# A change to a kernel

A Trainium2 kernel in raw Bass. Each change is traced through the code before it is run; then its result is given, and at the end why.

## The inputs

From the reference program:

~~~python
kernel_name = 'mk_hybrid_d1_jaxref_r8_50ffb7'
~~~

The reference program's inputs, by name, type and shape:

~~~text
L0_attn_a_x: float32 [16, 256, 128]
L0_attn_a_Wq: float32 [128, 128]
L0_attn_a_Wk: float32 [128, 128]
L0_attn_a_Wv: float32 [128, 128]
L0_attn_a_Wo: float32 [128, 128]
L0_attn_a_bo: float32 [128]
L0_attn_a_rel_emb: float32 [32, 16]
L0_attn_b_Wq: float32 [128, 1024]
L0_attn_b_Wkv: float32 [128, 2048]
L0_attn_b_Wout: float32 [1024, 128]
L0_attn_b_bout: float32 [128]
L0_ffn_gate_w: float32 [16, 128]
L0_ffn_Wg: float32 [16, 256, 128]
L0_ffn_Wu: float32 [16, 256, 128]
L0_ffn_Wd: float32 [16, 128, 256]
L0_ffn_Ws_g: float32 [256, 128]
L0_ffn_Ws_u: float32 [256, 128]
L0_ffn_Ws_d: float32 [128, 256]
~~~

## The kernel

This version passes the check below. Parts that the changes do not touch are left out, as marked.

~~~python
import math
from contextlib import ExitStack, contextmanager
import numpy as np
import concourse.bass as bass
from concourse import mybir
F32 = mybir.dt.float32
F32R = mybir.dt.float32r
BF16 = mybir.dt.bfloat16
ALU = mybir.AluOpType
ACT = mybir.ActivationFunctionType
AX = mybir.AxisListType
NB = 16
N = 256
D = 128
NH = 2
# ... lines 16 to 19 left out
def semaphores(nc, tag, names):
    held = {n: nc.alloc_semaphore(tag + n) for n in names.split()}
    yield held
    nc.clear_and_free_semaphores(list(held.values()))
    nc.all_engine_barrier()
def need(eng, sem, value):
    if isinstance(value, int) and value <= 0:
        return
    eng.wait_ge(sem, value)
def values(eng, *terms):
    return [t if isinstance(t, int) else eng.snap(t) for t in terms]
def stats_tiles(nc, dve, chain, x, b, stat, mv, gate):
    for half in range(NH):
# ... lines 33 to 35 left out
    for half in range(NH):
        last = nc.vector.bn_aggr(mv[:, half, :], stat[:, half, :])
# ... lines 38 to 44 left out
    for half in range(NH):
        last = nc.vector.tensor_scalar(xn[:, half, :], x[:, 2 * b + half, :], mv[:, half, 0:1],
                                       rstd[:, 1, half:half + 1], ALU.subtract, ALU.mult)
# ... lines 48 to 58 left out
def causal_attention(nc, ctx, x, ident, x_in, wq, wk, wv, wo, bo, rel_emb, buckets):
# ... lines 60 to 66 left out
    def sb(name, shape, dt=F32):
        return ctx.enter_context(nc.sbuf_tensor("a_" + name, shape, dt))
    def bank(name):
        return ctx.enter_context(nc.psum_tensor("a_" + name, [128, 512], F32))
    w_in = sb("w_in", [128, 4, D])
    w_hi, w_lo = sb("w_hi", [128, 3, D], F32R), sb("w_lo", [128, 3, D], F32R)
    bo_all = sb("bo_all", [128, D])
    rel = sb("rel", [64, H])
    hot = sb("hot", [64, 384])
# ... lines 76 to 79 left out
    xn = sb("xn", [128, NH, D])
    xt_hi, xt_lo = sb("xt_hi", [128, N], F32R), sb("xt_lo", [128, N], F32R)
# ... lines 82 to 96 left out
    S, PT = [bank("S0"), bank("S1")], [bank("PT0"), bank("PT1")]
# ... lines 98 to 101 left out
    s = ctx.enter_context(semaphores(nc, "a_", names))
# ... lines 103 to 119 left out
    def _(sp):
        for n, w in enumerate((wq, wk, wv, wo)):
            sp.dma_start(w_in[:, n, :], w).then_inc(s["w_loaded"], 16)
# ... lines 123 to 125 left out
        sp.dma_start(hot[0:33, :], buckets).then_inc(s["hot_loaded"], 16)
        sp.dma_start(x[:, 2:NT, :], x_tiles[:, 2:NT, :]).then_inc(s["x_loaded"], 16)
        sp.dma_start(bo_all[:, :], bo.rearrange("(a d) -> a d", a=1).broadcast_to([128, D])).then_inc(s["bo_loaded"], 16)
# ... lines 129 to 135 left out
        def pack(b, par):
# ... lines 137 to 141 left out
            for side in range(2):
                for m, count in RUNS[side]:
                    src = bass.AP(tensor=parts, offset=((par * 2 + side) * 128 * 3 + DH * PARTS[m][side]) * N,
# ... lines 145 to 152 left out
    def _(pool):
# ... lines 154 to 165 left out
        def prep(b):
# ... lines 167 to 172 left out
            nc.gpsimd.tensor_tensor(x[:, bass.ds(2 * b, 2), :], x[:, bass.ds(2 * b, 2), :],
                                    bo_all[:, :].rearrange("p (a d) -> p a d", a=1).broadcast_to([128, NH, D]),
# ... lines 175 to 183 left out
    def _(pe):
# ... lines 185 to 187 left out
        nc.tensor.matmul(M[0:H, 0:384], rel[0:33, :], hot[0:33, :], start=True, stop=True).then_inc(s["dist_done"], 1)
        def transpose_x(b):
# ... lines 190 to 193 left out
            for half in range(NH):
                last = nc.tensor.transpose(M[:, 128 * half:128 * half + 128], xn[:, half, :], ident[:, :])
            last.then_inc(s["xt"], 1)
        def project(b):
            pe.wait_ge(s["w_split"], 2)
            pe.wait_ge(s["xtl"], b + 1)
            need(pe, s["rs"], b)
            for side in range(2):
                out = QK[:, N * side:N * side + N]
                nc.tensor.matmul(out, w_hi[:, side, :], xt_hi[:, :], start=True, stop=False)
                nc.tensor.matmul(out, w_hi[:, side, :], xt_lo[:, :], start=False, stop=False)
                last = nc.tensor.matmul(out, w_lo[:, side, :], xt_hi[:, :], start=False, stop=True)
            last.then_inc(s["qk"], 1)
            for half in range(NH):
                out, cols = M[:, D * half:D * half + D], slice(128 * half, 128 * half + 128)
                nc.tensor.matmul(out, xt_hi[:, cols], w_hi[:, 2, :], start=True, stop=False)
                nc.tensor.matmul(out, xt_lo[:, cols], w_hi[:, 2, :], start=False, stop=False)
                last = nc.tensor.matmul(out, xt_hi[:, cols], w_lo[:, 2, :], start=False, stop=True)
# ... lines 212 to 219 left out
        def transpose_p(b, h):
# ... lines 221 to 230 left out
            for c in range(3):
                last = nc.tensor.transpose(PT[h % 2][:, TB[c]:TB[c] + 128], prob[h % 4][:, 128 * c:128 * c + 128],
                                           ident[:, :])
# ... lines 234 to 247 left out
        def turn_o(b, j):
            pe.wait_ge(s["ots"], GROUPS * b + j + 1)
            need(pe, s["o"], GROUPS * b + j)
            for half in range(NH):
                last = nc.tensor.transpose(ON[:, 128 * half:128 * half + 128], o_t[:, 128 * half:128 * half + 128],
                                           ident[:, :])
            last.then_inc(s["on"], 1)
        def turn_back(b, free_of):
            pe.wait_ge(s["o"], GROUPS * (b + 1))
            need(pe, s["vs"], free_of)
            for half in range(NH):
                last = nc.tensor.transpose(M[:, 128 * half:128 * half + 128], o[:, half, :], ident[:, :])
            last.then_inc(s["of"], 1)
        def project_out(b):
            pe.wait_ge(s["ofs"], b + 1)
            for half in range(NH):
                last = nc.tensor.matmul(M[:, D * half:D * half + D], of_t[:, 128 * half:128 * half + 128],
                                        w_in[:, 3, :], start=True, stop=True)
# ... lines 266 to 291 left out
    def _(act):
        def prep_a(b):
            act.wait_ge(s["xt"], b + 1)
            need(act, s["v"], b)
            nc.scalar.copy(xt_hi[:, :], M[:, 0:N]).then_inc(s["xth"], 1)
        def prep_b(b):
            act.wait_ge(s["qk"], b + 1)
            need(act, s["kept"], 96 * b)
            nc.scalar.copy(part[0][:, :], QK[:, :]).then_inc(s["q1"], 1)
        def prep_c(b, par):
# ... lines 302 to 305 left out
            nc.scalar.copy(v_pad[par][:, :, :, 0:DH],
                           M[:, 0:NH * D].rearrange("p (t h r) -> p t h r", t=NH, r=DH)).then_inc(s["vs"], 1)
        def prep_d(b):
            act.wait_ge(s["rs"], b + 1)
            nc.scalar.copy(part[1][:, :], rest[:, :]).then_inc(s["q2"], 1)
# ... lines 311 to 315 left out
        def copy_p(b, h):
# ... lines 317 to 321 left out
            nc.scalar.copy(prob_t[h % 8][:, :], PT[h % 2][:, 0:384]).then_inc(s["pta"], 1)
        def copy_o(b, j):
            act.wait_ge(s["ot"], GROUPS * b + j + 1)
            need(act, s["on"], GROUPS * b + j)
            nc.scalar.copy(o_t[:, :], OT[:, 0:N]).then_inc(s["ots"], 1)
# ... lines 327 to 330 left out
        def iteration(b, par, attend, prep):
            for step in range(H if attend else 12):
# ... lines 333 to 349 left out
                if step == 9 and real(b - 1):
                    act.wait_ge(s["of"], b)
                    nc.scalar.copy(of_t[:, :], M[:, 0:N]).then_inc(s["ofs"], 1)
        stepper(act, iteration)
    @blk.vector
    def _(dve):
        dve.wait_ge(s["w_loaded"], 64)
        nc.vector.tensor_copy(w_hi[:, :, :], w_in[:, 0:3, :]).then_inc(s["w_split"], 1)
        dve.wait_ge(s["w_split"], 1)
        nc.vector.tensor_tensor(w_lo[:, :, :], w_in[:, 0:3, :], w_hi[:, :, :].bitcast(F32), ALU.subtract).then_inc(s["w_split"], 1)
# ... lines 360 to 367 left out
        def prep_n(b):
            dve.wait_ge(s["rstd"], b + 1)
            need(dve, s["xt"], b)
            norm_tiles(nc, x, b, mv, rstd, xn).then_inc(s["xn_r"], 1)
        def prep_b(b):
            dve.wait_ge(s["xth"], b + 1)
            nc.vector.tensor_tensor(xt_lo[:, :], M[:, 0:N], xt_hi[:, :].bitcast(F32), ALU.subtract).then_inc(s["xtl"], 1)
# ... lines 375 to 378 left out
        def copy_and_bias(b, h, cb, ch, attend, copy):
# ... lines 380 to 382 left out
            if copy:
# ... lines 384 to 415 left out
        def iteration(b, par, attend, prep):
            for step in range(H if attend else 12):
# ... lines 418 to 431 left out
                if step == 11 and real(b - 1):
                    dve.wait_ge(s["wo"], b)
                    dve.wait_ge(s["xb"], b)
                    tiles = bass.ds(2 * (b - 1), 2)
# ... lines 436 to 439 left out
    for it in range(lead):
# ... lines 441 to 444 left out
    for it in range(count, count + depth):
        iteration(it, it % 2)
def within(b, count):
    return not isinstance(b, int) or 0 <= b < count
def expert_choice_ffn(nc, tag, x, ident, gate_w, wg, wu, wd, ws_g, ws_u, ws_d, slots):
    E, F, CAP = 16, 256, 32
    FT = F // 128
    EC = E * CAP
    JE = 128 // CAP
    NJ = E // JE
    BG = 128 // E
    NG = NB // BG
    with ExitStack() as ctx:
        def sb(name, shape, dt=F32):
            return ctx.enter_context(nc.sbuf_tensor(tag + name, shape, dt))
# ... lines 460 to 462 left out
        slot = sb("slot", [128, CAP])
        xn_all = sb("xn_all", [128, NT, D])
        with ExitStack() as sub:
            normalise_and_share(nc, tag + "s_", sub, x, ident, gate_w, ws_g, ws_u, ws_d, slots, logits, xn_all, slot,
                                E, F, FT, CAP)
        with ExitStack() as sub:
            route(nc, tag + "r_", sub, ident, logits, weight, place, E, CAP, BG, NG)
        with ExitStack() as mid:
            eo_all = mid.enter_context(nc.sbuf_tensor(tag + "eo_all", [128, NB, NJ, D], F32))
            with ExitStack() as sub:
                xg_hi = sub.enter_context(nc.sbuf_tensor(tag + "xg_hi", [128, E, NB, CAP], F32R))
                xg_lo = sub.enter_context(nc.sbuf_tensor(tag + "xg_lo", [128, E, NB, CAP], F32R))
                with ExitStack() as inner:
                    gather(nc, tag + "g_", inner, xn_all, place, slot, xg_hi, xg_lo, E, CAP)
                with ExitStack() as inner:
                    experts(nc, tag + "e_", inner, xg_hi, xg_lo, wg, wu, wd, eo_all, E, F, FT, CAP)
            with ExitStack() as sub:
                combine(nc, tag + "c_", sub, x, ident, place, weight, slot, eo_all, E, CAP, NJ)
def normalise_and_share(nc, tag, ctx, x, ident, gate_w, ws_g, ws_u, ws_d, slots, logits, xn_all, slot, E, F, FT, CAP):
    sb = lambda name, shape, dt=F32: ctx.enter_context(nc.sbuf_tensor(tag + name, shape, dt))
    bank = lambda name: ctx.enter_context(nc.psum_tensor(tag + name, [128, 512], F32))
    C = 2 * F + E
    w_in, w_hi, w_lo = sb("w_in", [128, C]), sb("w_hi", [128, C], F32R), sb("w_lo", [128, C], F32R)
    w_down = sb("w_down", [128, FT, D])
    consts, gate = sb("consts", [128, 2]), sb("gate", [128, 1])
    stat, mv, rstd = sb("stat", [128, NH, 6]), sb("mv", [128, 2, NH, 2]), sb("rstd", [128, 2, 2, NH])
    xn = [sb(f"xn{u}", [128, NH, D]) for u in range(2)]
    xt_hi = [sb(f"xt_hi{u}", [128, N], F32R) for u in range(2)]
    xt_lo = [sb(f"xt_lo{u}", [128, N], F32R) for u in range(2)]
    act_g = [sb(f"act_g{u}", [128, FT, N]) for u in range(2)]
    hid = [sb(f"hid{u}", [128, FT, N]) for u in range(2)]
    XT, G, U = ([bank(n + str(u)) for u in range(2)] for n in ("XT", "G", "U"))
    L, Y = bank("L"), bank("Y")
    names = "w_loaded d_loaded split ready mv veps rstd prep xn kept xt xth xtl gu lg lgc gel hid y xadd"
    s = ctx.enter_context(semaphores(nc, tag, names))
    blk = ctx.enter_context(nc.Block())
    DEPTH, LEAD = 4, 6
    @blk.sync
    def _(sp):
        for src, at in ((ws_g, 0), (ws_u, F), (gate_w, 2 * F)):
            sp.dma_start(w_in[:, at:at + src.shape[1]], src).then_inc(s["w_loaded"], 16)
        sp.dma_start(slot[:, :], slots.rearrange("(a c) -> a c", a=1).broadcast_to([128, CAP])).then_inc(s["d_loaded"], 16)
        sp.dma_start(w_down[:, :, :], ws_d.rearrange("(t p) d -> p t d", p=128)).then_inc(s["d_loaded"], 16)
    @blk.gpsimd
    def _(pool):
# ... lines 508 to 510 left out
        def iteration(it, par):
            if within(it, NB):
                pool.wait_ge(s["mv"], it + 1)
                need(pool, s["xn"], it - 1)
                rstd_tiles(nc, pool, mv[:, par], consts, rstd[:, par], s["veps"], it + 1).then_inc(s["rstd"], 1)
            b = it - 1
            if within(b, NB):
                pool.wait_ge(s["xn"], b + 1)
                nc.gpsimd.tensor_copy(xn_all[:, bass.ds(2 * b, NH), :], xn[1 - par][:, :, :]).then_inc(s["kept"], 1)
        pipelined(pool, iteration, NB, DEPTH, LEAD)
        pool.wait_ge(s["kept"], NB)
    @blk.vector
    def _(dve):
        dve.wait_ge(s["w_loaded"], 48)
        dve.wait_ge(s["split"], 1)
        nc.vector.tensor_tensor(w_lo[:, :], w_in[:, :], w_hi[:, :].bitcast(F32), ALU.subtract).then_inc(s["split"], 1)
        def iteration(it, par):
            b = it - 2
            if within(b, NB):
                dve.wait_ge(s["xth"], b + 1)
                need(dve, s["lg"], b - 1)
                nc.vector.tensor_tensor(xt_lo[par][:, :], XT[par][:, 0:N], xt_hi[par][:, :].bitcast(F32),
                                        ALU.subtract).then_inc(s["xtl"], 1)
            b = it - 4
            if within(b, NB):
                dve.wait_ge(s["y"], b + 1)
                nc.vector.tensor_tensor(x[:, bass.ds(2 * b, NH), :], x[:, bass.ds(2 * b, NH), :],
                                        Y[:, 0:N].rearrange("p (t d) -> p t d", t=NH), ALU.add).then_inc(s["xadd"], 1)
            b = it - 3
            if within(b, NB):
                dve.wait_ge(s["gel"], b + 1)
                need(dve, s["y"], b - 1)
                nc.vector.tensor_tensor(hid[1 - par][:, :, :], act_g[1 - par][:, :, :],
                                        U[1 - par][:, :].rearrange("p (t s) -> p t s", t=FT), ALU.mult).then_inc(s["hid"], 1)
            b = it - 1
            if within(b, NB):
                dve.wait_ge(s["rstd"], b + 1)
                need(dve, s["xt"], b - 1)
                need(dve, s["kept"], b - 1)
                norm_tiles(nc, x, b, mv[:, 1 - par], rstd[:, 1 - par], xn[1 - par]).then_inc(s["xn"], 1)
            if within(it, NB):
                chain = Chain(dve, s["prep"], 3, it)
                stats_tiles(nc, dve, chain, x, it, stat, mv[:, par], gate).then_inc(s["mv"], 1)
                chain.close()
        pipelined(dve, iteration, NB, DEPTH, LEAD)
    @blk.scalar
    def _(act):
# ... lines 558 to 568 stand in the diff
                need(act, s["hid"], b - 1)
                nc.scalar.activation(act_g[par][:, :, :], G[par][:, :].rearrange("p (t s) -> p t s", t=FT),
                                     ACT.Gelu).then_inc(s["gel"], 1)
# ... lines 572 to 591 stand in the diff
                need(pe, s["hid"], b - 1)
                for bank_, at in ((G[par], 0), (U[par], F)):
                    for t in range(FT):
                        out, cols = bank_[:, N * t:N * t + N], slice(at + 128 * t, at + 128 * t + 128)
                        nc.tensor.matmul(out, w_hi[:, cols], xt_hi[par][:, :], start=True, stop=False)
                        nc.tensor.matmul(out, w_hi[:, cols], xt_lo[par][:, :], start=False, stop=False)
                        last = nc.tensor.matmul(out, w_lo[:, cols], xt_hi[par][:, :], start=False, stop=True)
                last.then_inc(s["gu"], 1)
                need(pe, s["lgc"], b)
                for half in range(NH):
                    out, rows, cols = L[:, E * half:E * half + E], slice(128 * half, 128 * half + 128), slice(2 * F, C)
                    nc.tensor.matmul(out, xt_hi[par][:, rows], w_hi[:, cols], start=True, stop=False)
                    nc.tensor.matmul(out, xt_lo[par][:, rows], w_hi[:, cols], start=False, stop=False)
                    last = nc.tensor.matmul(out, xt_hi[par][:, rows], w_lo[:, cols], start=False, stop=True)
                last.then_inc(s["lg"], 1)
            b = it - 3
            if within(b, NB):
                pe.wait_ge(s["hid"], b + 1)
                need(pe, s["xadd"], b)
                for half in range(NH):
                    for t in range(FT):
# ... lines 613 to 618 stand in the diff
    top, low, total = sb("top", [128, NT]), sb("low", [128, NT, E]), sb("total", [128, 2, NT])
    left = [sb(f"left{n}", [128, NG, N]) for n in range(2)]
    best = [sb(f"best{n}", [128, 8]) for n in range(NG)]
    chosen, count, ones = sb("chosen", [128, NG, N]), sb("count", [128, NG, N]), sb("ones", [128, N])
    ranked = sb("ranked", [128, NG, N])
    W = [ctx.enter_context(nc.psum_tensor(tag + f"W{g}", [128, 512], F32)) for g in range(NG)]
    P = [ctx.enter_context(nc.psum_tensor(tag + f"P{g}", [128, 512], F32)) for g in range(NG)]
    s = ctx.enter_context(semaphores(nc, tag, "low exped link weighed turned back"))
    blk = ctx.enter_context(nc.Block())
    flat = lambda t: t[:, :, :, :].rearrange("p t b e -> p (t b) e")
    over = lambda ap: ap.rearrange("p (t a) -> p t a", a=1).broadcast_to([128, NT, E])
    @blk.scalar
    def _(act):
        act.wait_ge(s["low"], 1)
        nc.scalar.activation(low[:, :, :], low[:, :, :], ACT.Exp).then_inc(s["exped"], 1)
    @blk.tensor
    def _(pe):
        pe.wait_ge(s["weighed"], 1)
        for g in range(NG):
            for half in range(NH):
                tiles = weight[:, half, BG * g:BG * (g + 1), :].rearrange("p b e -> p (b e)")
                last = nc.tensor.transpose(W[g][:, 128 * half:128 * half + 128], tiles, ident[:, :])
            last.then_inc(s["turned"], 1)
        for g in range(NG):
            pe.wait_ge(s["back"], g + 1)
            for half in range(NH):
                last = nc.tensor.transpose(P[g][:, 128 * half:128 * half + 128], ranked[:, g, 128 * half:128 * half + 128],
                                           ident[:, :])
            last.then_inc(s["turned"], 1)
    @blk.vector
    def _(dve):
# ... lines 650 to 665 left out
        for r in range(CAP // 8):
# ... lines 667 to 670 left out
                last = nc.vector.match_replace(left[1 - r % 2][:, g, :], best[g][:, :], left[r % 2][:, g, :], -1.0)
            link(last)
        link(nc.vector.tensor_scalar(chosen[:, :, :], left[(CAP // 8) % 2][:, :, :], 0.0, None, ALU.is_lt))
        for g in range(NG):
            last = nc.vector.tensor_tensor_scan(count[:, g, :], ones[:, :], chosen[:, g, :], 0.0, ALU.mult, ALU.add)
        link(last)
        for g in range(NG):
            nc.vector.tensor_tensor(ranked[:, g, :], count[:, g, :], chosen[:, g, :], ALU.mult).then_inc(s["back"], 1)
        for g in range(NG):
            dve.wait_ge(s["turned"], NG + g + 1)
            for half in range(NH):
                tiles = place[:, half, BG * g:BG * (g + 1), :].rearrange("p b e -> p (b e)")
                nc.vector.tensor_copy(tiles, P[g][:, 128 * half:128 * half + 128])
def is_in_slot(nc, out, place, slot, half, b, E, CAP):
    at = place[:, half, bass.ds(b, 1), :].rearrange("p a (e b) -> p (a e) b", b=1).broadcast_to([128, E, CAP])
    all_slots = slot[:, :].rearrange("p (a c) -> p a c", a=1).broadcast_to([128, E, CAP])
    return nc.vector.tensor_tensor(out, at, all_slots, ALU.is_equal)
def gather(nc, tag, ctx, xn_all, place, slot, xg_hi, xg_lo, E, CAP):
    sb = lambda name, shape, dt=F32: ctx.enter_context(nc.sbuf_tensor(tag + name, shape, dt))
    bank = lambda name: ctx.enter_context(nc.psum_tensor(tag + name, [128, 512], F32))
    xs_hi = [sb(f"xs_hi{u}", [128, NH, D], F32R) for u in range(2)]
# ... lines 692 to 698 stand in the diff
    def _(pool):
        def iteration(it, par):
            if within(it, NB):
                pool.wait_ge(s["hi"], it + 1)
                need(pool, s["got"], it - 1)
                nc.gpsimd.tensor_tensor(xs_lo[par][:, :, :], xn_all[:, bass.ds(2 * it, NH), :],
                                        xs_hi[par][:, :, :].bitcast(F32), ALU.subtract).then_inc(s["lo"], 1)
        pipelined(pool, iteration, NB, DEPTH, LEAD)
    @blk.scalar
    def _(act):
        def iteration(it, par):
            if within(it, NB):
                need(act, s["got"], it - 1)
                nc.scalar.copy(xs_hi[par][:, :, :], xn_all[:, bass.ds(2 * it, NH), :]).then_inc(s["hi"], 1)
            b = it - 1
            if within(b, NB):
# ... lines 715 to 720 stand in the diff
        def iteration(it, par):
            if within(it, NB):
                need(dve, s["got"], it - 1)
                for half in range(NH):
# ... lines 725 to 734 stand in the diff
        def iteration(it, par):
            if within(it, NB):
# ... lines 737 to 743 stand in the diff
                                                start=(half == 0), stop=(half == NH - 1))
                last.then_inc(s["got"], 1)
        pipelined(pe, iteration, NB, DEPTH, LEAD)
def experts(nc, tag, ctx, xg_hi, xg_lo, wg, wu, wd, eo_all, E, F, FT, CAP):
    S = NB * CAP
    ST = S // 128
# ... lines 750 to 764 stand in the diff
            iteration(e, e, 0)
        with eng.Fori(1, E // UNROLL) as i:
            for u in range(UNROLL):
                iteration(UNROLL * i + u, u, i)
        iteration(E, 0, E // UNROLL)
    def half_count(e, u, i):
        return (UNROLL // 2) * i + u // 2 + 1
# ... lines 772 to 784 stand in the diff
                             eo[u % 2][CAP * r:CAP * r + CAP, :, :]).then_inc(s[f"moved{u % 2}"], 16)
        def iteration(e, u, i):
            if not (isinstance(e, int) and e + 2 >= E):
                load(e + 2, (u + 2) % UNROLL, i + (u + 2) // UNROLL)
            if not (isinstance(e, int) and e == 0):
                v, = values(sp, e)
                sp.wait_ge(s["eo"], v)
                move((u - 1) % UNROLL, i - 1 if u == 0 else i)
        load(0, 0, 0)
        load(1, 1, 0)
        for e in range(UNROLL):
            iteration(e, e, 0)
        with sp.Fori(1, E // UNROLL - 1) as i:
            for u in range(UNROLL):
                iteration(UNROLL * i + u, u, i)
        for e in range(E - UNROLL, E):
            iteration(e, e % UNROLL, E // UNROLL - 1)
        sp.wait_ge(s["eo"], E)
        move(UNROLL - 1, E // UNROLL - 1)
        for u in range(2):
            sp.wait_ge(s[f"moved{u}"], 64 * E // 2)
    @blk.scalar
# ... lines 807 to 815 stand in the diff
                    act.wait_ge(s["gu"], FT * e + t + 1)
                    need(act, s["hid"], FT * (e - 1) + t + 1)
                    nc.scalar.activation(act_g[:, t, :], G[t][:, :], ACT.Gelu).then_inc(s["gel"], 1)
        turns(act, iteration)
    @blk.gpsimd
    def _(pool):
# ... lines 822 to 828 stand in the diff
    def _(dve):
        def down(e, u, i):
            dve.wait_ge(s["y"], e + 1)
            n = half_count(e, u, i)
            need(dve, s[f"moved{u % 2}"], 64 * (n - 1))
            nc.vector.tensor_copy(eo[u % 2][:, :, :], Y[u % 2][:, :].rearrange("p (t d) -> p t d", t=ST)).then_inc(s["eo"], 1)
        def iteration(e, u, i):
            if not (isinstance(e, int) and e == 0):
                e1, u1 = e - 1, (u - 1) % UNROLL
                for t in range(FT):
                    dve.wait_ge(s["gel"], FT * e1 + t + 1)
                    need(dve, s["y"], e1 - 1)
                    nc.vector.tensor_tensor(hid[u1 % 2][:, t, :], act_g[:, t, :], U[t][:, :], ALU.mult).then_inc(s["hid"], 1)
            if not (isinstance(e, int) and e < 2):
                u2 = (u - 2) % UNROLL
                down(e - 2, u2, i - 1 if u < 2 else i)
        turns(dve, iteration)
        down(E - 1, UNROLL - 1, E // UNROLL - 1)
    @blk.tensor
# ... lines 848 to 859 stand in the diff
                pe.wait_ge(s["w_lo"], e + 1)
                hi = xg_hi[:, bass.ds(e, 1), :, :].rearrange("p a b c -> p (a b c)")
                lo = xg_lo[:, bass.ds(e, 1), :, :].rearrange("p a b c -> p (a b c)")
                for t in range(FT):
                    need(pe, s["hid"], FT * (e - 1) + t + 1)
                    for k, bank_ in enumerate((G[t], U[t])):
                        cols = slice(128 * t, 128 * t + 128)
                        nc.tensor.matmul(bank_[:, :], w_hi[u % 2][:, k, cols], hi, start=True, stop=False)
                        nc.tensor.matmul(bank_[:, :], w_hi[u % 2][:, k, cols], lo, start=False, stop=False)
                        last = nc.tensor.matmul(bank_[:, :], w_lo[u % 2][:, k, cols], hi, start=False, stop=True)
                    last.then_inc(s["gu"], 1)
            if not (isinstance(e, int) and e == 0):
                down(e - 1, (u - 1) % UNROLL, i - 1 if u == 0 else i)
        turns(pe, iteration)
def combine(nc, tag, ctx, x, ident, place, weight, slot, eo_all, E, CAP, NJ):
    sb = lambda name, shape, dt=F32: ctx.enter_context(nc.sbuf_tensor(tag + name, shape, dt))
    bank = lambda name: ctx.enter_context(nc.psum_tensor(tag + name, [128, 512], F32))
    hot = [sb(f"hot{u}", [128, NH, E, CAP]) for u in range(2)]
    mix = [sb(f"mix{u}", [128, NH, E, CAP]) for u in range(2)]
    mix_t = [sb(f"mix_t{u}", [128, NJ, N]) for u in range(2)]
    T = [[bank(f"T{u}{k}") for k in range(2)] for u in range(2)]
# ... lines 881 to 887 stand in the diff
            if within(it, NB):
                pool.wait_ge(s["hot"], it + 1)
                need(pool, s["t1"], it - 1)
                w = weight[:, :, bass.ds(it, 1), :].rearrange("p t a e -> p t e a").broadcast_to([128, NH, E, CAP])
                nc.gpsimd.tensor_tensor(mix[par][:, :, :, :], hot[par][:, :, :, :], w, ALU.mult).then_inc(s["mix"], 1)
        pipelined(pool, iteration, NB, DEPTH, LEAD)
    @blk.vector
    def _(dve):
        def iteration(it, par):
            if within(it, NB):
                need(dve, s["mix"], it - 1)
# ... lines 899 to 910 stand in the diff
                                        Y[par][:, 0:N].rearrange("p (t d) -> p t d", t=NH), ALU.add).then_inc(s["xadd"], 1)
        pipelined(dve, iteration, NB, DEPTH, LEAD)
# ... lines 913 to 939 stand in the diff
                need(pe, s["xadd"], b - 1)
                for half in range(NH):
                    for j in range(NJ):
                        rows = eo_all[:, bass.ds(b, 1), j, :].rearrange("p a d -> p (a d)")
                        last = nc.tensor.matmul(Y[1 - par][:, D * half:D * half + D],
                                                mix_t[1 - par][:, j, 128 * half:128 * half + 128], rows,
                                                start=(j == 0), stop=(j == NJ - 1))
                last.then_inc(s["y"], 1)
        pipelined(pe, iteration, NB, DEPTH, LEAD)
def rotary_attention(nc, ctx, x, ident, wqk, wv, wout, bout, cos, sin):
    H, DH = 16, 64
    PAIRS = H // 2
    W = 2 * N
    LT, LS, LP, LO = 2, 5, 5, 6
    def sb(name, shape, dt=F32):
        return ctx.enter_context(nc.sbuf_tensor("b_" + name, shape, dt))
    def bank(name):
        return ctx.enter_context(nc.psum_tensor("b_" + name, [128, 512], F32))
    CW = 3 * H * DH
    VC = 2 * H * DH
    w_in, w_hi, w_lo = sb("w_in", [128, CW]), sb("w_hi", [128, CW], F32R), sb("w_lo", [128, CW], F32R)
    w_out = sb("w_out", [128, PAIRS, D])
    b_all = sb("b_all", [128, D])
# ... lines 963 to 965 left out
    xn = sb("xn", [128, NH, D])
    xt_hi, xt_lo = sb("xt_hi", [128, N], F32R), sb("xt_lo", [128, N], F32R)
# ... lines 968 to 979 left out
    S, PT = [bank("S0"), bank("S1")], [bank("PT0"), bank("PT1")]
    OT, M, QK, VY = bank("OT"), bank("M"), bank("QK"), bank("VY")
    names = ("w_loaded c_loaded hi split ready prep mv veps rstd xn xb xt xth xtl qkp sw tu qk qh ql vp vs "
             "sc mx ex tr pt rc rw nt nts ot o y xadd")
    s = ctx.enter_context(semaphores(nc, "b_", names))
# ... lines 985 to 998 left out
    def projected(b, step, lag, prep):
        at = step - lag
        if at % 2 == 0:
            return None
        if at < 5:
            return (b, PAIRS - 2 + at // 2) if within(b, NB) and not (at < 0 and isinstance(b, int) and b == 0) else None
        return (b + 1, at // 2 - 2) if prep else None
# ... lines 1006 to 1009 left out
    blk = ctx.enter_context(nc.Block())
    @blk.sync
    def _(sp):
        sp.dma_start(w_in[:, 0:VC], wqk).then_inc(s["w_loaded"], 16)
        sp.dma_start(w_in[:, VC:CW], wv).then_inc(s["w_loaded"], 16)
# ... lines 1015 to 1017 left out
        sp.dma_start(b_all[:, :], bout.rearrange("(a d) -> a d", a=1).broadcast_to([128, D])).then_inc(s["c_loaded"], 16)
    @blk.gpsimd
    def _(pool):
# ... lines 1021 to 1028 left out
        def prep_x(b):
            pool.wait_ge(s["xn"], b + 1)
            nc.gpsimd.tensor_tensor(x[:, bass.ds(2 * b, 2), :], x[:, bass.ds(2 * b, 2), :],
                                    b_all[:, :].rearrange("p (a d) -> p a d", a=1).broadcast_to([128, NH, D]),
# ... lines 1033 to 1062 left out
    def _(pe):
        pe.wait_ge(s["c_loaded"], 64)
        pe.wait_ge(s["split"], 1)
        def transpose_x(b):
            pe.wait_ge(s["xn"], b + 1)
            need(pe, s["sw"], PAIRS * b)
            for half in range(NH):
                last = nc.tensor.transpose(QK[:, 128 * half:128 * half + 128], xn[:, half, :], ident[:, :])
            last.then_inc(s["xt"], 1)
        def project(b, p, bank=QK, banks=1):
            pe.wait_ge(s["xtl"], b + 1)
            need(pe, s["sw"], PAIRS * b + p + 1 - banks)
            for k in range(2):
                out, cols = bank[:, N * k:N * k + N], slice(128 * (2 * p + k), 128 * (2 * p + k) + 128)
                nc.tensor.matmul(out, w_hi[:, cols], xt_hi[:, :], start=True, stop=False)
                nc.tensor.matmul(out, w_hi[:, cols], xt_lo[:, :], start=False, stop=False)
                last = nc.tensor.matmul(out, w_lo[:, cols], xt_hi[:, :], start=False, stop=True)
            last.then_inc(s["qkp"], 1)
        def project_v(b, c):
            pe.wait_ge(s["xtl"], b + 1)
# ... lines 1083 to 1087 left out
            nc.tensor.matmul(VY[:, :], xt_hi[:, rows], w_hi[:, cols], start=True, stop=False)
            nc.tensor.matmul(VY[:, :], xt_lo[:, rows], w_hi[:, cols], start=False, stop=False)
            nc.tensor.matmul(VY[:, :], xt_hi[:, rows], w_lo[:, cols], start=False, stop=True).then_inc(s["vp"], 1)
# ... lines 1091 to 1100 left out
        def transpose_p(b, h):
            pe.wait_ge(s["ex"], H * b + h + 1)
            need(pe, s["pt"], H * b + h - 1)
            for t in range(NH):
                for kt in range(NH):
                    last = nc.tensor.transpose(PT[h % 2][:, N * kt + 128 * t:N * kt + 128 * t + 128],
                                               prob[h % 4][:, t, 128 * kt:128 * kt + 128], ident[:, :])
# ... lines 1108 to 1119 left out
        def turn_sums(b, p):
            pe.wait_ge(s["rw"], PAIRS * b + p + 1)
            need(pe, s["nts"], PAIRS * b + p)
            for t in range(NH):
                last = nc.tensor.transpose(M[:, 128 * t:128 * t + 128],
                                           r_wide[p % 2][:, t, :, :].rearrange("p h d -> p (h d)"), ident[:, :])
            last.then_inc(s["nt"], 1)
        def project_out(b):
            pe.wait_ge(s["o"], PAIRS * (b + 1))
            pe.wait_ge(s["vs"], 4 * min(b + 2, NB) if isinstance(b, int) else 4 * (b + 2))
            for half in range(NH):
                for p in range(PAIRS):
                    last = nc.tensor.matmul(VY[:, D * half:D * half + D], o_t[:, p, 128 * half:128 * half + 128],
# ... lines 1133 to 1159 left out
    def _(act):
        act.wait_ge(s["w_loaded"], 32)
        nc.scalar.copy(w_hi[:, :], w_in[:, :]).then_inc(s["hi"], 1)
        def prep_t(b):
            act.wait_ge(s["xt"], b + 1)
            need(act, s["qkp"], PAIRS * b)
            need(act, s["vp"], 4 * b)
            nc.scalar.copy(xt_hi[:, :], QK[:, 0:N]).then_inc(s["xth"], 1)
        def copy_v(b, par, c):
            act.wait_ge(s["vp"], 4 * b + c + 1)
            need(act, s["ot"], PAIRS * (b - 1))
            nc.scalar.copy(v[par][:, c // 2, 512 * (c % 2):512 * (c % 2) + 512], VY[:, :]).then_inc(s["vs"], 1)
# ... lines 1172 to 1178 left out
        def copy_p(b, h):
            act.wait_ge(s["tr"], H * b + h + 1)
            need(act, s["ot"], PAIRS * b + h // 2 - 1)
            nc.scalar.copy(prob_t[h % 4][:, :, :], PT[h % 2][:, :].rearrange("p (k q) -> p k q", k=NH)).then_inc(s["pt"], 1)
        def copy_sums(b, p):
            act.wait_ge(s["nt"], PAIRS * b + p + 1)
            need(act, s["o"], PAIRS * b + p)
            nc.scalar.copy(r_t[:, :], M[:, 0:N]).then_inc(s["nts"], 1)
        def split_hi(b, p):
            act.wait_ge(s["qk"], PAIRS * b + p + 1)
            need(act, s["sc"], H * (b - 1) + 2 * p + 2)
            nc.scalar.copy(qk_hi[:, p, :], qk[p % 2][:, :]).then_inc(s["qh"], 1)
# ... lines 1191 to 1211 left out
    def _(dve):
        dve.wait_ge(s["hi"], 1)
        nc.vector.tensor_tensor(w_lo[:, :], w_in[:, :], w_hi[:, :].bitcast(F32), ALU.subtract).then_inc(s["split"], 1)
# ... lines 1215 to 1220 left out
        def prep_n(b):
            dve.wait_ge(s["rstd"], b + 1)
            need(dve, s["xt"], b)
            norm_tiles(nc, x, b, mv, rstd, xn).then_inc(s["xn"], 1)
        def prep_b(b):
            dve.wait_ge(s["xth"], b + 1)
            nc.vector.tensor_tensor(xt_lo[:, :], QK[:, 0:N], xt_hi[:, :].bitcast(F32), ALU.subtract).then_inc(s["xtl"], 1)
        def rotate(b, p, bank=QK):
# ... lines 1229 to 1259 left out
        def iteration(b, par, attend, prep):
            for step in range(H if attend else DRAIN):
                if attend:
                    greatest(b, step)
                if step == Y_STEP + 1 and not (isinstance(b, int) and b == 0):
                    dve.wait_ge(s["y"], b)
                    dve.wait_ge(s["xb"], b)
                    tiles = bass.ds(2 * (b - 1), 2)
# ... lines 1268 to 1284 left out
def distance_buckets():
    hot = np.zeros((33, 384), np.float32)
    for u in range(384):
        n = 127 - u + 128
        if n < 0:
            hot[32, u] = 1.0
        elif n < 16:
            hot[n, u] = 1.0
        else:
            hot[min(16 + int(math.log(n / 16) / math.log(8) * 16 + 1e-9), 31), u] = 1.0
    return hot
def load_constants(nc, x, x_in, ident, ident_in, with_x):
    with nc.semaphore("ident_loaded") as loaded, nc.Block() as blk:
        @blk.sync
        def _(sp):
            sp.dma_start(ident[:, :], ident_in).then_inc(loaded, 16)
# ... lines 1301 to 1309 left out
def build(nc, t, out, parts=("a", "f1", "b", "f2")):
    with ExitStack() as top:
        x = top.enter_context(nc.sbuf_tensor("tokens", [128, NT, D], F32))
        ident = top.enter_context(nc.sbuf_tensor("identity", [128, 128], F32))
        load_constants(nc, x, t["x"], ident, t["ident"], parts[0] != "a")
        for part in parts:
            if part == "a":
                with ExitStack() as ctx:
                    causal_attention(nc, ctx, x, ident, t["x"], t["a_wq"], t["a_wk"], t["a_wv"], t["a_wo"], t["a_bo"],
                                     t["rel_emb"], t["buckets"])
            elif part == "b":
                with ExitStack() as ctx:
                    rotary_attention(nc, ctx, x, ident, t["b_wqk"], t["b_wv"], t["b_wout"], t["b_bout"], t["cos"], t["sin"])
            else:
                expert_choice_ffn(nc, part + "_", x, ident, t["gate_w"], t["wg"], t["wu"], t["wd"], t["ws_g"], t["ws_u"],
# ... lines 1325 to 1336 left out
def constants():
    cos, sin = rotation()
    return {"ident": np.eye(128, dtype=np.float32), "buckets": distance_buckets(), "cos": cos, "sin": sin,
            "slots": np.arange(1, 33, dtype=np.float32)}
def laid_out(i):
# ... lines 1342 to 1344 left out
    wqk = np.stack([wq.reshape(D, 8, 128), wk.reshape(D, 8, 128)], 2).reshape(D, 2048)
    return {"b_wqk": wqk, "b_wv": np.ascontiguousarray(wv), "b_wout": i[B + "Wout"], "b_bout": i[B + "bout"],
            "x": i[A + "x"], "a_wq": i[A + "Wq"], "a_wk": i[A + "Wk"], "a_wv": i[A + "Wv"], "a_wo": i[A + "Wo"],
            "a_bo": i[A + "bo"], "rel_emb": i[A + "rel_emb"],
            "gate_w": swap(i[Fn + "gate_w"]), "wg": swap(i[Fn + "Wg"]), "wu": swap(i[Fn + "Wu"]), "wd": swap(i[Fn + "Wd"]),
# ... lines 1350 to 1360 left out
~~~

## The check

Each version is built for the chip and then run in the instruction-level simulator with its race detector on. The run must end, and the outputs must be finite and agree with the reference within bounds. A version can fail by a data race, a semaphore race, a deadlock, NaN or inf, wrong values, a read of memory that it has not written, or a refusal by the build. The simulator fills memory that was never written with NaN and refuses most reads of bytes that still belong to an earlier tile.

## Change 1, to the kernel above

~~~diff
--- before.py
+++ after.py
@@ -558,11 +558,6 @@
         act.wait_ge(s["w_loaded"], 48)
         nc.scalar.copy(w_hi[:, :], w_in[:, :]).then_inc(s["split"], 1)
         def iteration(it, par):
-            b = it - 1
-            if within(b, NB):
-                act.wait_ge(s["xt"], b + 1)
-                need(act, s["lg"], b - 1)
-                nc.scalar.copy(xt_hi[1 - par][:, :], XT[1 - par][:, 0:N]).then_inc(s["xth"], 1)
             b = it - 2
             if within(b, NB):
                 act.wait_ge(s["gu"], b + 1)
@@ -572,20 +567,17 @@
                 act.wait_ge(s["lg"], b + 1)
                 nc.scalar.copy(logits[:, :, bass.ds(b, 1), :].rearrange("p t a e -> p t (a e)"),
                                L[:, 0:NH * E].rearrange("p (t e) -> p t e", t=NH)).then_inc(s["lgc"], 1)
+            b = it - 1
+            if within(b, NB):
+                act.wait_ge(s["xt"], b + 1)
+                need(act, s["lg"], b - 1)
+                nc.scalar.copy(xt_hi[1 - par][:, :], XT[1 - par][:, 0:N]).then_inc(s["xth"], 1)
         pipelined(act, iteration, NB, DEPTH, LEAD)
     @blk.tensor
     def _(pe):
         pe.wait_ge(s["d_loaded"], 32)
         pe.wait_ge(s["split"], 2)
         def iteration(it, par):
-            b = it - 1
-            if within(b, NB):
-                pe.wait_ge(s["xn"], b + 1)
-                need(pe, s["xtl"], b - 1)
-                for half in range(NH):
-                    last = nc.tensor.transpose(XT[1 - par][:, 128 * half:128 * half + 128], xn[1 - par][:, half, :],
-                                               ident[:, :])
-                last.then_inc(s["xt"], 1)
             b = it - 2
             if within(b, NB):
                 pe.wait_ge(s["xtl"], b + 1)
@@ -613,6 +605,14 @@
                         last = nc.tensor.matmul(Y[:, D * half:D * half + D], hid[1 - par][:, t, 128 * half:128 * half + 128],
                                                 w_down[:, t, :], start=(t == 0), stop=(t == FT - 1))
                 last.then_inc(s["y"], 1)
+            b = it - 1
+            if within(b, NB):
+                pe.wait_ge(s["xn"], b + 1)
+                need(pe, s["xtl"], b - 1)
+                for half in range(NH):
+                    last = nc.tensor.transpose(XT[1 - par][:, 128 * half:128 * half + 128], xn[1 - par][:, half, :],
+                                               ident[:, :])
+                last.then_inc(s["xt"], 1)
         pipelined(pe, iteration, NB, DEPTH, LEAD)
 def route(nc, tag, ctx, ident, logits, weight, place, E, CAP, BG, NG):
     sb = lambda name, shape, dt=F32: ctx.enter_context(nc.sbuf_tensor(tag + name, shape, dt))
@@ -692,7 +692,7 @@
     xs_lo = [sb(f"xs_lo{u}", [128, NH, D], F32R) for u in range(2)]
     hot = [[sb(f"hot{u}{half}", [128, E, CAP], F32R) for half in range(NH)] for u in range(2)]
     XH, XL = ([bank(n + str(u)) for u in range(2)] for n in ("XH", "XL"))
-    s = ctx.enter_context(semaphores(nc, tag, "hi lo hot got outh outl"))
+    s = ctx.enter_context(semaphores(nc, tag, "hi lo hot got outh out0 out1"))
     blk = ctx.enter_context(nc.Block())
     DEPTH, LEAD = 2, 4
     @blk.gpsimd
@@ -715,6 +715,9 @@
                 act.wait_ge(s["got"], b + 1)
                 nc.scalar.copy(xg_hi[:, :, bass.ds(b, 1), :].rearrange("p e a c -> p e (a c)"),
                                XH[1 - par][:, :].rearrange("p (e c) -> p e c", c=CAP)).then_inc(s["outh"], 1)
+                if par == 1:
+                    nc.scalar.copy(xg_lo[:, :, bass.ds(b, 1), :].rearrange("p e a c -> p e (a c)"),
+                                   XL[0][:, :].rearrange("p (e c) -> p e c", c=CAP)).then_inc(s["out0"], 2)
         pipelined(act, iteration, NB, DEPTH, LEAD)
     @blk.vector
     def _(dve):
@@ -725,10 +728,10 @@
                     last = is_in_slot(nc, hot[par][half][:, :, :], place, slot, half, it, E, CAP)
                 last.then_inc(s["hot"], 1)
             b = it - 1
-            if within(b, NB):
+            if within(b, NB) and par == 0:
                 dve.wait_ge(s["got"], b + 1)
                 nc.vector.tensor_copy(xg_lo[:, :, bass.ds(b, 1), :].rearrange("p e a c -> p e (a c)"),
-                                      XL[1 - par][:, :].rearrange("p (e c) -> p e c", c=CAP)).then_inc(s["outl"], 1)
+                                      XL[1][:, :].rearrange("p (e c) -> p e c", c=CAP)).then_inc(s["out1"], 2)
         pipelined(dve, iteration, NB, DEPTH, LEAD)
     @blk.tensor
     def _(pe):
@@ -737,7 +740,7 @@
                 for n in ("hot", "lo"):
                     pe.wait_ge(s[n], it + 1)
                 need(pe, s["outh"], it - 1)
-                need(pe, s["outl"], it - 1)
+                need(pe, s[f"out{par}"], it - par)
                 for out, xs in ((XH[par], xs_hi[par]), (XL[par], xs_lo[par])):
                     for half in range(NH):
                         last = nc.tensor.matmul(out[:, :], xs[:, half, :], hot[par][half][:, :, :],
@@ -750,15 +753,15 @@
     UNROLL = 4
     sb = lambda name, shape, dt=F32: ctx.enter_context(nc.sbuf_tensor(tag + name, shape, dt))
     bank = lambda name: ctx.enter_context(nc.psum_tensor(tag + name, [128, 512], F32))
-    w_in = [sb(f"w_in{u}", [128, 2, F]) for u in range(2)]
+    w_in = [sb(f"w_in{u}", [128, 2, F]) for u in range(UNROLL)]
     w_hi = [sb(f"w_hi{u}", [128, 2, F], F32R) for u in range(2)]
     w_lo = [sb(f"w_lo{u}", [128, 2, F], F32R) for u in range(2)]
-    w_down = [sb(f"w_down{u}", [128, FT, D]) for u in range(2)]
+    w_down = [sb(f"w_down{u}", [128, FT, D]) for u in range(UNROLL)]
     act_g = sb("act_g", [128, FT, S])
     hid = [sb(f"hid{u}", [128, FT, S]) for u in range(2)]
     eo = [sb(f"eo{u}", [128, ST, D]) for u in range(2)]
     G, U, Y = ([bank(n + str(t)) for t in range(2)] for n in ("G", "U", "Y"))
-    s = ctx.enter_context(semaphores(nc, tag, "w_in0 w_in1 wd0 wd1 w_hi w_lo gu gel hid y eo moved0 moved1"))
+    s = ctx.enter_context(semaphores(nc, tag, "w_in0 w_in1 w_in2 w_in3 wd0 wd1 wd2 wd3 w_hi w_lo gu gel hid y eo moved0 moved1"))
     blk = ctx.enter_context(nc.Block())
     def turns(eng, iteration):
         for e in range(UNROLL):
@@ -772,13 +775,12 @@
     @blk.sync
     def _(sp):
         def load(e, u, i):
-            n = half_count(e, u, i)
-            a, b, c = values(sp, e, n, e - 1)
+            a, c = values(sp, e, e - 3)
             need(sp, s["w_lo"], c)
             for k, w in enumerate((wg, wu)):
-                sp.dma_start(w_in[u % 2][:, k, :], w[bass.ds(a, 1), :, :].rearrange("a p f -> p (a f)")).then_inc(s[f"w_in{u % 2}"], 16)
+                sp.dma_start(w_in[u][:, k, :], w[bass.ds(a, 1), :, :].rearrange("a p f -> p (a f)")).then_inc(s[f"w_in{u}"], 16)
             need(sp, s["y"], c)
-            sp.dma_start(w_down[u % 2][:, :, :], wd[bass.ds(a, 1), :, :].rearrange("a (t p) d -> p (a t) d", p=128)).then_inc(s[f"wd{u % 2}"], 16)
+            sp.dma_start(w_down[u][:, :, :], wd[bass.ds(a, 1), :, :].rearrange("a (t p) d -> p (a t) d", p=128)).then_inc(s[f"wd{u}"], 16)
         def move(u, i):
             for r in range(4):
                 sp.dma_start(eo_all[CAP * u:CAP * u + CAP, r::4, bass.ds(i, 1), :].rearrange("p b a d -> p b (a d)"),
@@ -807,9 +809,9 @@
     def _(act):
         def iteration(e, u, i):
             if within(e, E):
-                act.wait_ge(s[f"w_in{u % 2}"], 32 * half_count(e, u, i))
+                act.wait_ge(s[f"w_in{u}"], 32 * (i + 1))
                 need(act, s["gu"], FT * (e - 1))
-                nc.scalar.copy(w_hi[u % 2][:, :, :], w_in[u % 2][:, :, :]).then_inc(s["w_hi"], 1)
+                nc.scalar.copy(w_hi[u % 2][:, :, :], w_in[u][:, :, :]).then_inc(s["w_hi"], 1)
             e, u = e - 1, (u - 1) % UNROLL
             if within(e, E):
                 for t in range(FT):
@@ -822,7 +824,7 @@
         def iteration(e, u, i):
             if within(e, E):
                 pool.wait_ge(s["w_hi"], e + 1)
-                nc.gpsimd.tensor_tensor(w_lo[u % 2][:, :, :], w_in[u % 2][:, :, :], w_hi[u % 2][:, :, :].bitcast(F32),
+                nc.gpsimd.tensor_tensor(w_lo[u % 2][:, :, :], w_in[u][:, :, :], w_hi[u % 2][:, :, :].bitcast(F32),
                                         ALU.subtract).then_inc(s["w_lo"], 1)
         turns(pool, iteration)
     @blk.vector
@@ -848,12 +850,12 @@
     def _(pe):
         def down(e, u, i):
             pe.wait_ge(s["hid"], FT * (e + 1))
-            pe.wait_ge(s[f"wd{u % 2}"], 16 * half_count(e, u, i))
+            pe.wait_ge(s[f"wd{u}"], 16 * (i + 1))
             need(pe, s["eo"], e - 1)
             for st in range(ST):
                 for t in range(FT):
                     last = nc.tensor.matmul(Y[u % 2][:, D * st:D * st + D], hid[u % 2][:, t, 128 * st:128 * st + 128],
-                                            w_down[u % 2][:, t, :], start=(t == 0), stop=(t == FT - 1))
+                                            w_down[u][:, t, :], start=(t == 0), stop=(t == FT - 1))
             last.then_inc(s["y"], 1)
         def iteration(e, u, i):
             if within(e, E):
@@ -881,7 +883,7 @@
     Y = [bank(f"Y{u}") for u in range(2)]
     s = ctx.enter_context(semaphores(nc, tag, "hot mix t0 t1 ta tv y xadd"))
     blk = ctx.enter_context(nc.Block())
-    DEPTH, LEAD = 3, 6
+    DEPTH, LEAD = 4, 6
     @blk.gpsimd
     def _(pool):
         def iteration(it, par):
@@ -899,12 +901,12 @@
                 for half in range(NH):
                     last = is_in_slot(nc, hot[par][:, half, :, :], place, slot, half, it, E, CAP)
                 last.then_inc(s["hot"], 1)
-            b = it - 1
+            b = it - 2
             if within(b, NB):
                 dve.wait_ge(s["t1"], b + 1)
                 need(dve, s["y"], b - 1)
-                nc.vector.tensor_copy(mix_t[1 - par][:, 2:4, :], T[1 - par][1][:, :].rearrange("p (j s) -> p j s", j=2)).then_inc(s["tv"], 1)
-            b = it - 2
+                nc.vector.tensor_copy(mix_t[par][:, 2:4, :], T[par][1][:, :].rearrange("p (j s) -> p j s", j=2)).then_inc(s["tv"], 1)
+            b = it - 4
             if within(b, NB):
                 dve.wait_ge(s["y"], b + 1)
                 nc.vector.tensor_tensor(x[:, bass.ds(2 * b, NH), :], x[:, bass.ds(2 * b, NH), :],
@@ -913,27 +915,28 @@
     @blk.scalar
     def _(act):
         def iteration(it, par):
-            b = it - 1
+            b = it - 2
             if within(b, NB):
                 act.wait_ge(s["t0"], b + 1)
                 need(act, s["y"], b - 1)
-                nc.scalar.copy(mix_t[1 - par][:, 0:2, :], T[1 - par][0][:, :].rearrange("p (j s) -> p j s", j=2)).then_inc(s["ta"], 1)
+                nc.scalar.copy(mix_t[par][:, 0:2, :], T[par][0][:, :].rearrange("p (j s) -> p j s", j=2)).then_inc(s["ta"], 1)
         pipelined(act, iteration, NB, DEPTH, LEAD)
     @blk.tensor
     def _(pe):
         def iteration(it, par):
-            if within(it, NB):
-                pe.wait_ge(s["mix"], it + 1)
+            b = it - 1
+            if within(b, NB):
+                pe.wait_ge(s["mix"], b + 1)
                 for k, (freed, signal) in enumerate((("ta", "t0"), ("tv", "t1"))):
-                    need(pe, s[freed], it - 1)
+                    need(pe, s[freed], b - 1)
                     for j in range(2 * k, 2 * k + 2):
                         for half in range(NH):
                             at = N * (j % 2) + 128 * half
                             last = nc.tensor.transpose(
-                                T[par][k][:, at:at + 128],
-                                mix[par][:, half, 4 * j:4 * j + 4, :].rearrange("p e c -> p (e c)"), ident[:, :])
+                                T[1 - par][k][:, at:at + 128],
+                                mix[1 - par][:, half, 4 * j:4 * j + 4, :].rearrange("p e c -> p (e c)"), ident[:, :])
                     last.then_inc(s[signal], 1)
-            b = it - 1
+            b = it - 3
             if within(b, NB):
                 pe.wait_ge(s["ta"], b + 1)
                 pe.wait_ge(s["tv"], b + 1)
~~~

### Trace

1. The diff, in order.
 - `normalise_and_share`, scalar: the `xt_hi` copy (b = it-1) moves to the end of the iteration.
 - Same function, tensor: the `XT` transposes (b = it-1) move to the end.
 - `gather`: semaphore `outl` becomes `out0`, `out1`, raised by 2. Scalar copies `XL[0]` when par is 1, vector copies `XL[1]` when par is 0, and the tensor wait is `out{par}` at it - par.
 - `experts`: `w_in` and `w_down` go from 2 to 4 slots, with semaphores `w_in0..3` and `wd0..3`; the load guard becomes e - 3 and the consumer waits use i + 1.
 - `combine`: DEPTH 3 to 4. Transposes move to it-1, the `mix_t` copies to it-2, the `Y` matmuls to it-3, the `x` add to it-4.

2. `normalise_and_share`: can the new order close a cycle?
 - Tensor, iteration it: gu/lg(it-2) needs xtl(it-2), the first item of vector iteration it. That needs xth(it-2), the last item of scalar it-1, and that needs xt(it-2), the last item of tensor it-1.
 - Tensor's y(it-3) needs hid(it-3) and xadd(it-4), both in vector it. These need gel(it-3) from scalar it-1 and y(it-4) from tensor it-1.
 - Tensor's transposes(it-1) need xn(it-1), later in vector it. That needs rstd(it-1) from pool it-1 and older xt and kept counts.
 - Scalar it: gelu(it-2) and the logits copy need gu and lg(it-2), earlier in tensor it; then xth(it-1) needs xt(it-1), the last of tensor it.
 Each dependence goes to an earlier iteration or to an item earlier in the same one without returning, so the graph is acyclic.

3. Do the slots still hold there? `xt_hi[1 - par]` for b overwrites b-2. `need(act, s["lg"], b - 1)` means lg(b-2) is done, and lg follows the gu matmuls on the tensor queue; MATMULs complete in program order by the Trainium skill's TensorE page. The vector read of `xt_hi` precedes xtl, on which gu waited. `XT[1 - par]` for b needs xtl at b-1, so xtl(b-2), which itself waited on xth(b-2). All waits travelled with the blocks. First trips: it=1 does only the b=0 transpose and copy; it=2 does gu(0), gelu(0), then transpose 1. Last: it=16 transposes b=15, it=17 gu(15), it=18 y(15), it=19 xadd(15). DEPTH 4 reaches 19. The body of `pipelined` is partly left out; the printed tail is `range(count, count + depth)`.

4. `gather`: are all 16 `XL` results copied? it=1 (par 1): scalar copies b=0 from `XL[0]`, out0 = 2. it=2 (par 0): vector copies b=1 from `XL[1]`, out1 = 2. it=15: scalar b=14, out0 = 16. it=16 has par 0 by `it % 2` in the tail and vector takes b=15. it=17 gives b=16, outside. None is missed.

5. Do the tensor waits match? it=0 and it=1 give it - par = 0 and skip. it=2 waits out0 >= 2, met only by b=0, the previous user of `XL[0]`. it=3 waits out1 >= 2, met by b=1. it=8 waits out0 >= 8, raised by b=0,2,4,6; b=6 is the slot's last user. it=15 waits out1 >= 14, raised through b=13. One engine feeds each semaphore, so no other increment can meet a wait.

6. Is the added scalar read ordered after the matmul? It follows `act.wait_ge(s["got"], b + 1)`, and got rides on the last `XL` matmul. The two scalar copies read `XH[0]` and `XL[0]` and write different tensors. Vector touches only `XL[1]`, so no bank is shared by the two readers. Scalar may read PSUM, and `xg_hi` already takes the same F32 to F32R copy. An increment of 2 on a compute instruction is unusual: the skill's overview lists "compute semaphores by 1". DMA completions show that `then_inc` takes a value, but no printed compute line uses one other than 1, so a refusal stays a small possibility. A cycle is not: tensor it needs only copies of b=it-2, issued in iteration it-1.

7. `experts` space, per partition. `w_in` 8192, `w_hi` 4096, `w_lo` 4096, `w_down` 4096, `act_g` 4096, `hid` 8192, `eo` 4096: 36864. With tokens 16384, identity 512, routing tensors about 6144, slot 128, `xn_all` 16384, `eo_all` 32768 and `xg_*` 65536 the sum is about 174700 bytes, far below 208 KiB. PSUM is unchanged at six banks.

8. Does e - 3 protect a slot? load(e) writes slot e mod 4, last used by e-4. `w_lo` >= e-3 means pool finished e-4, and pool waited on `w_hi` there, so scalar's read is over too. `y` >= e-3 means down(e-4) has read `w_down`. load(4) waits for 1; load(5), from sp iteration 3, waits for 2; load(15) waits for 12. Loads 0 to 3 have c <= 0 and skip.

9. Do the counts match? Slot u receives 32 per load, and load(4i+u) is number i+1: `32 * (i + 1)`. Element 0 waits w_in0 >= 32; element 9 (u=1, i=2) waits w_in1 >= 96; element 15 waits w_in3 >= 128. Could two rounds share a semaphore in flight, which the skill's DMA page warns against? Round i+1 is issued only after w_lo(e-4), past scalar's wait, so the two DMAs counted are exactly those wanted. For `wd`, down is called with `(u - 1) % UNROLL` and `i - 1 if u == 0 else i`: e=4 calls down(3,3,0), wd3 >= 16; the final call is down(15,3,3), wd3 >= 64. The next load of that slot waits on y(e-4). Pool, scalar and tensor all index with the same u, and `half_count` survives for vector's `down`.

10. Can sp stall? load(e+2) now waits for less than before, y >= e-1, and precedes the wait eo >= e. down(e-2) needs wd loaded in sp iteration e-4. No cycle.

11. `combine` parities. b=it-1: `T[1 - par]`, `mix[1 - par]`; b=it-2: `mix_t[par]`, `T[par]`; b=it-3: `Y[1 - par]`, `mix_t[1 - par]`; b=it-4: `Y[par]`. All equal b mod 2.
 Reuse: `T` waits ta/tv >= b-1, so copies of b-2; `mix_t` waits y >= b-1; `Y` waits xadd >= b-1; `mix[par]` waits t1 >= it-1, so transposes of it-2. Each names the slot's previous reader.

12. `combine` cycles and ends. Vector it: hot(it) needs mix(it-2); tv(it-2) needs t1(it-2) from tensor it-1; xadd(it-4) needs y(it-4), tensor it-1. Tensor it: transposes(it-1) need mix(it-1), whose hot is in vector it-1, and tv(it-3) from vector it-1; y(it-3) needs xadd(it-5), vector it-1. No loop forms. it=19 gives xadd(15), so DEPTH 4 suffices; register trips begin at LEAD 6, where b = it-4 = 2 is positive.

13. Weighing: no race, stall or miscounted slot appears. The riskiest new access is scalar's read of `XL[0]`, closed by `act.wait_ge(s["got"], b + 1)` before it and `need(pe, s[f"out{par}"], it - par)` after it. The residual doubt is the increment of 2. The forecast is that the version passes.

Verdict before the run: it passes the check (chance of passing: 88 in 100).

### Result

The version passed the check.

## Why change 1 passed

A near version failed with a data race:

~~~text
PsumBankConflict: PSUM bank conflict (core 0): Activation READ(f1_g_XL0) and the earlier DVE READ(f1_g_XL0) both use PSUM bank 2, partitions 0-31, and nothing orders them: the earlier instruction is DVE instruction #1771 and engine Activation is only synchronized with DVE instructions through #1768.
Prior Instruction I-3501 : DVE TensorCopy wait:S[f1_g_got]>=1 out=[dt.float32r@f1_xg_lo_set+4096:[[8192, 128], [512, 8], [1, 32]]] in=[dt.float32@f1_g_XL0_set+256:[[512, 128], [1, 256]]]  update:S[f1_g_outl]++1
Current Instruction I-3423 : ACT TensorCopy out=[dt.float32r@f1_xg_lo_set:[[8192, 128], [512, 8], [1, 32]]] in=[dt.float32@f1_g_XL0_set:[[512, 128], [1, 256]]]  update:S[f1_g_outh]++1
~~~

From that version to this one (the hunks that bear on the fault; one other is left out):

~~~diff
--- before.py
+++ after.py
@@ -715,7 +715,8 @@
                 act.wait_ge(s["got"], b + 1)
                 nc.scalar.copy(xg_hi[:, :, bass.ds(b, 1), :].rearrange("p e a c -> p e (a c)"),
-                               XH[1 - par][:, :].rearrange("p (e c) -> p e c", c=CAP))
-                nc.scalar.copy(xg_lo[:, 0:E // 2, bass.ds(b, 1), :].rearrange("p e a c -> p e (a c)"),
-                               XL[1 - par][:, 0:CAP * E // 2].rearrange("p (e c) -> p e c", c=CAP)).then_inc(s["outh"], 1)
+                               XH[1 - par][:, :].rearrange("p (e c) -> p e c", c=CAP)).then_inc(s["outh"], 1)
+                if par == 1:
+                    nc.scalar.copy(xg_lo[:, :, bass.ds(b, 1), :].rearrange("p e a c -> p e (a c)"),
+                                   XL[0][:, :].rearrange("p (e c) -> p e c", c=CAP)).then_inc(s["out0"], 2)
         pipelined(act, iteration, NB, DEPTH, LEAD)
     @blk.vector
@@ -728,8 +729,8 @@
                 last.then_inc(s["hot"], 1)
             b = it - 1
-            if within(b, NB):
+            if within(b, NB) and par == 0:
                 dve.wait_ge(s["got"], b + 1)
-                nc.vector.tensor_copy(xg_lo[:, E // 2:E, bass.ds(b, 1), :].rearrange("p e a c -> p e (a c)"),
-                                      XL[1 - par][:, CAP * E // 2:CAP * E].rearrange("p (e c) -> p e c", c=CAP)).then_inc(s["outl"], 1)
+                nc.vector.tensor_copy(xg_lo[:, :, bass.ds(b, 1), :].rearrange("p e a c -> p e (a c)"),
+                                      XL[1][:, :].rearrange("p (e c) -> p e c", c=CAP)).then_inc(s["out1"], 2)
         pipelined(dve, iteration, NB, DEPTH, LEAD)
     @blk.tensor
@@ -740,5 +741,5 @@
                     pe.wait_ge(s[n], it + 1)
                 need(pe, s["outh"], it - 1)
-                need(pe, s["outl"], it - 1)
+                need(pe, s[f"out{par}"], it - par)
                 for out, xs in ((XH[par], xs_hi[par]), (XL[par], xs_lo[par])):
                     for half in range(NH):
~~~

The place most easily broken is the evacuation of `XL` in `gather`, which this change divides between the scalar and vector engines. It holds because the division is by whole bank. Scalar reads only `XL[0][:, :]`, under `if par == 1:`, and vector reads only `XL[1][:, :]`, under `within(b, NB) and par == 0`. No two reading engines meet in one `XL` bank. Reads against the next matmul are ordered by `act.wait_ge(s["got"], b + 1)` or `dve.wait_ge(s["got"], b + 1)` before, and by `need(pe, s[f"out{par}"], it - par)` after.

The near version divided each bank by columns: scalar took `XL[1 - par][:, 0:CAP * E // 2]`, vector `XL[1 - par][:, CAP * E // 2:CAP * E]`. Both waited only on `got`, so nothing ordered one against the other. The message names exactly that pair: ACT I-3423 reading `f1_g_XL0_set` and DVE I-3501 reading `f1_g_XL0_set+256`, both in bank 2, partitions 0-31. The columns are disjoint and both accesses are reads, yet the message reports a conflict. The PSUM page of the Trainium skill states the same rule: two engines on one bank and quadrant at once collide, reads against reads included, disjoint columns too.

The trace in hindsight. The forecast was right. Step 6 decided it: "Vector touches only `XL[1]`, so no bank is shared by the two readers", with the counts of steps 4 and 5 behind it. Recounted, out0 reaches 2 at it=1 and 16 at it=15, out1 reaches 16 at it=16, and the `experts` tiles sum to 36864 bytes. The pass settles, for build and simulator, the doubt in step 6 about `then_inc` of 2 on a compute instruction; behaviour on a chip is not run. Steps 3 and 4 rest partly on the left-out body of `pipelined`, and step 7 partly on unprinted routing tensors.

To carry over. When a change shares the evacuation of PSUM between ScalarE and VectorE, check that the two engines never read the same bank and partitions without an order between them; disjoint columns and read-only access do not excuse it.
